# A change to a kernel

A Trainium2 kernel in raw Bass. Each change is traced through the code before it is run; then its result is given, and at the end why.

## The inputs

The reference program's inputs, by name, type and shape:

~~~text
x: float32 [3125, 128]
src: int32 [100000]
dst: int32 [100000]
edge_attr_128: float32 [100000, 128]
L0_gnn_W_in: float32 [128, 128]
L0_gnn_b_in: float32 [128]
L0_gnn_W_out: float32 [128, 128]
L0_gnn_b_out: float32 [128]
L0_gnn_W_root: float32 [128, 128]
L0_gnn_b_root: float32 [128]
L1_gnn_global_feat: float32 [1, 128]
L1_gnn_W_c: float32 [384, 128]
L1_gnn_b_c: float32 [128]
L1_gnn_W1: float32 [128, 128]
L1_gnn_b1: float32 [128]
L1_gnn_W2: float32 [128, 128]
L1_gnn_b2: float32 [128]
L1_gnn_W3: float32 [128, 128]
L1_gnn_b3: float32 [128]
L2_gnn_W: float32 [256, 128]
L2_gnn_b: float32 [128]
L2_gnn_gamma: float32 [128]
L2_gnn_beta: float32 [128]
~~~

## The kernel

This version passes the check below. Parts that the changes do not touch are left out, as marked.

~~~python
from contextlib import ExitStack
import numpy as np
import concourse.bass as bass
from concourse import mybir
ALU = mybir.AluOpType
ACT = mybir.ActivationFunctionType
AX = mybir.AxisListType
F32 = mybir.dt.float32
F16 = mybir.dt.float16
BF16 = mybir.dt.bfloat16
I32 = mybir.dt.int32
U32 = mybir.dt.uint32
P = 128
# ... lines 14 to 16 left out
LOW_SCALE = 4096.0
ALPHA = 0.1
STEPS = 10
QUAD = 4
BATCH = 40
ROWS_OF = 8
WINDOW = 20
BANKS = 4
HOTS = 6
HOTS_ACT = 3
KEY = 4096
ACCS = 4
SLICE = 512
LOW_BITS = 7
GROUP = 5
# ... lines 32 to 37 left out
        self.region, self.at = region, 0
# ... lines 39 to 46 left out
        self.eng, self.sem, self.base, self.n = eng, sem, 0, 0
    def done(self, ins):
        ins.then_inc(self.sem, 1)
        self.n += 1
        self.eng.wait_ge(self.sem, self.base + self.n)
    def total(self):
        return self.base + self.n
    def at(self, value):
        self.base, self.n = value, 0
def gnn_program(nc, t, out):
    N, D = t["x"].shape
    E = t["src"].shape[0]
    assert D == P
    NB = ceil_div(N, P)
    NP = NB * P
# ... lines 62 to 67 left out
    NWH = NWIN // 2
    TURNS = ceil_div(TILES, BATCH)
    WINDOWS = NWIN // TURNS
# ... lines 71 to 79 left out
    XW = 3 * P + 1
    XWP = XW + 1
    with ExitStack() as ctx:
# ... lines 83 to 85 left out
        def sem(name):
            assert name not in sem_names
            sem_names[name] = ctx.enter_context(nc.semaphore(name))
            return sem_names[name]
# ... lines 90 to 93 left out
        x2_d = dram("x_after_l1", [NP, P])
        x3_d = dram("x_after_l2", [NP, P])
        xs_d = dram("x_teleport", [NP, P])
        ranges_d = dram("window_ranges", [NWIN, 3], I32)
        A = sb("A", [P, NB, NP], F16)
        region = sb("region", [P, 12760], F32)
        ident = sb("ident", [P, P], F32)
        ident16 = sb("ident16", [P, P], F16)
        ones_row = sb("ones_row", [1, P], F32)
# ... lines 103 to 115 left out
        before = prep.take(NWH)
# ... lines 117 to 149 left out
        eparts = eparts_flat.rearrange("p (k w) -> p k w", k=NB)
        xall = eparts_flat.bitcast(F32).rearrange("p (k w) -> p k w", k=NB)
        g_a = xparts.rearrange("p k w -> p (k w)")[:, 0:NB * 2 * P].bitcast(F16).rearrange("p (k w) -> p k w", k=NB)
        g_b = eparts
        AT_all = r.take(3 * GROUP * P // 2)
        AT = [AT_all[:, i * GROUP * P // 2:(i + 1) * GROUP * P // 2].bitcast(F16) for i in range(3)]
        wts_all = r.take(8 * P)
        wts = [wts_all[:, i * P:(i + 1) * P] for i in range(8)]
        WoT, WiT, WrT, Wc1, Wc2, W1, W2, W3 = wts
        Wx, Wa, gamma_bc, beta_bc = wts[0:4]
        trQ = wts_all[:, 4 * P:6 * P]
        xs_ring = wts_all[:, 0:GROUP * P].rearrange("p (u f) -> p u f", u=GROUP)
        l1 = Carver(AT_all)
        trA, trB = l1.take(3 * P), l1.take(2 * P)
        b0_row, b3_row = l1.take(P), l1.take(P)
        Wc3 = trA[:, 0:P]
        xb, ea = r.take(P), r.take(P)
        mean_o, part_o, part_i, mean_i = r.take(P), r.take(P), r.take(P), r.take(P)
        ya, yc = r.take(P), r.take(P)
        x1 = [r.take(P) for _ in range(3)]
        sp_a, sp_r, hid1, hid2, comb, x2t = (r.take(P) for _ in range(6))
        ex, rest = r.take(P), r.take(P)
        mean_in = xall
        cols = r.take(6)
        gf_col, bc_col, b1_col, b2_col, c0_col = (cols[:, i:i + 1] for i in range(5))
        ln_sets = []
        for _ in range(2):
            st, mv, small = r.take(6), r.take(2), r.take(5)
# ... lines 178 to 183 stand in the diff
        has_in, dtmp, dtmp2 = r.take(NB), r.take(NB), r.take(NB)
        ps = ctx.enter_context(nc.psum_tensor("ps", [P, 8, SLICE], F32))
        ps_flat = ps[:, :, :].rearrange("p b c -> p (b c)")
        s_ids = sem("ids_loaded")
        s_idf = sem("id_rows_filled")
        s_const = sem("constants_made")
        s_zero = sem("zeros_made")
# ... lines 191 to 220 left out
        s_aggO = sem("agg_out_ready")
        s_rO, s_rI, s_pO, s_pI = sem("recip_out"), sem("recip_in"), sem("part_out"), sem("part_in")
        s_mO, s_mI = sem("mean_out_ready"), sem("mean_in_ready")
        s_st = [None] + [sem(f"l1_stage{i}") for i in range(1, 8)]
        s_tr1, s_tr3, s_comb = sem("turned1"), sem("turned3"), sem("combined_ready")
        s_x1, s_h1, s_h2 = sem("x1_ready"), sem("h1_ready"), sem("h2_ready")
        s_ya = sem("x_used")
# ... lines 228 to 233 left out
        s_mIc = sem("mean_in_copied")
        s_fence = sem("bank_wait_taken")
        s_conv = [sem(f"blocks_turned{j}") for j in range(GROUP)]
        s_convd = [sem(f"blocks_put_back{j}") for j in range(GROUP)]
        s_x2, s_x2st = sem("x2_ready"), sem("x2_stored")
        s_ehi, s_er, s_ep = sem("exp_high"), sem("exp_rest"), sem("exp_parts_ready")
        s_xl, s_eal = sem("x_block_loaded"), sem("attr_block_loaded")
        s_gb, s_gbe = sem("l2_rows_spread"), sem("l2_rows_taken")
        s_disv, s_dis0, s_dis = sem("degrees_ready"), sem("degree_rsqrt"), sem("coefficients_ready")
        s_pE, s_sE, s_ln = sem("exp_low_part"), sem("exp_sum_ready"), sem("log_ready")
# ... lines 244 to 249 stand in the diff
        s_g, s_acc = sem("state_blocks_ready"), sem("propagated_ready")
        s_xsl = [sem(f"teleport_loaded{u}") for u in range(GROUP)]
        s_o, s_ost = sem("out_block_ready"), sem("out_stored")
        block = ctx.enter_context(nc.Block())
        def windows_after(q, quads):
            return range(q * WINDOWS // quads, (q + 1) * WINDOWS // quads)
        def tiles_of(q, tiles):
            return min(QUAD, tiles - QUAD * q)
        def load_first(eng, w):
            return eng.value_load(tab[0:1, bass.ds(w * 3, 1)], min_val=0, max_val=TILES)
        def load_begin(eng, w):
            return eng.value_load(tab[0:1, bass.ds(w * 3 + 1, 1)], min_val=0, max_val=NWIN * TABLE)
        def load_end(eng, w):
            return eng.value_load(tab[0:1, bass.ds(w * 3 + 2, 1)], min_val=HOTS, max_val=NWIN * TABLE)
        def tile_of(v, first, begin):
            return nc.s_assert_within(v + first - begin, 0, TABLE - HOTS, skip_runtime_bounds_check_because=
# ... lines 266 to 271 stand in the diff
            for m in range(4):
                body(m, m % 3, True, m >= 1, m >= 2, m >= 3)
            start = ch.total() if ch else 0
            with eng.Fori(0, (NB - 4) // 3) as i:
                if ch:
                    ch.at(start + i * (3 * per_turn))
                for u in range(3):
                    body(i * 3 + (4 + u), (4 + u) % 3, True, True, True, True)
                assert not ch or ch.n == 3 * per_turn, ch.n
            if ch:
                ch.at(start + (NB - 4) * per_turn)
            for m in range(NB, NB + 3):
                body(m, m % 3, False, m - 1 < NB, m - 2 < NB, True)
        def ln_begin(eng, ch, k, src):
            st, mv, ve, rs0, rs1, rs2, rstd = ln_sets[k]
            ch.done(nc.vector.bn_stats(st, src))
            eng.sem_inc(s_stats, 1)
            ch.done(nc.vector.bn_aggr(mv, st))
            nc.vector.tensor_scalar(ve, mv[:, 1:2], LN_EPS, None, ALU.add).then_inc(s_var[k], 1)
        def ln_end(eng, ch, k, count):
            st, mv, ve, rs0, rs1, rs2, rstd = ln_sets[k]
            eng.wait_ge(s_rs[k], count)
            ch.done(nc.vector.tensor_tensor(rs1, rs0, rs0, ALU.mult))
            ch.done(nc.vector.tensor_scalar(rs2, rs1, ve, -0.5, ALU.mult, ALU.mult))
            ch.done(nc.vector.scalar_tensor_tensor(rstd, rs2, 1.5, rs0, ALU.add, ALU.mult))
            return mv[:, 0:1], rstd
        def ln_act(eng, ch, k, count):
            st, mv, ve, rs0, rs1, rs2, rstd = ln_sets[k]
            eng.wait_ge(s_var[k], count)
            ch.done(nc.scalar.activation(rs1, ve, ACT.Ln))
            nc.scalar.activation(rs0, rs1, ACT.Exp, scale=-0.5).then_inc(s_rs[k], 1)
        @block.sync
        def _(sp):
# ... lines 305 to 347 left out
            def load_x(c, first):
                if not first:
                    sp.wait_ge(s_ya, c)
                sp.dma_start(xb, xpad[bass.ds(c * P, P), :]).then_inc(s_xl, 16)
            def load_ea(c, first):
                if not first:
                    sp.wait_ge(s_st[3], c)
                sp.dma_start(ea, accs[0][bass.ds(c * P, P), :]).then_inc(s_eal, 16)
            def store_x2(c):
                sp.wait_ge(s_x2, c + 1)
                sp.dma_start(x2_d[bass.ds(c * P, P), :], x2t).then_inc(s_x2st, 16)
# ... lines 359 to 364 left out
            with sp.Fori(3, NB) as m:
# ... lines 366 to 369 left out
            for c in range(NB - 3, NB):
                store_x2(c)
            sp.wait_ge(s_st[7], NB)
            sp.wait_ge(s_ep, NB)
            for dst_, src_ in ((Wx, t["L2_gnn_W"][0:P, :]), (Wa, t["L2_gnn_W"][P:2 * P, :])):
                sp.dma_start(dst_, src_).then_inc(s_w2, 16)
# ... lines 376 to 395 stand in the diff
                sp.wait_ge(s_g, n + NB - GROUP + 1)
                sp.dma_start(xs_ring[:, u, :], src[bass.ds(row * P, P), :]).then_inc(s_xsl[u], 16)
            with sp.Fori(0, STEPS - 1) as s:
                with sp.Fori(0, NB // GROUP) as i:
                    for u in range(GROUP):
                        load_xs(s * NB + i * GROUP + u, u, xs_d, i * GROUP + u)
            with sp.Fori(0, NB // GROUP) as i:
                for u in range(GROUP):
                    load_xs((STEPS - 1) * NB + i * GROUP + u, u, x3_d, i * GROUP + u)
            sp.wait_ge(s_ost, 16 * NB)
        @block.gpsimd
        def _(pool):
# ... lines 408 to 437 left out
            pool.sem_inc(s_free, BATCH - ACCS)
            def scatter(D, tiles):
                for j in range(tiles):
# ... lines 441 to 445 left out
                    pool.sem_inc(s_free, 1)
                    pool.indirect_dma_start(out=accs[j % ACCS], out_offset=bass.IndirectOffsetOnAxis(rows[:, j:j + 1], 0),
                                            in_=ring[:, j, :], in_offset=None,
                                            compute_op=ALU.add).then_inc(s_accz[j % ACCS], 16)
# ... lines 450 to 455 left out
            pool.sem_inc(s_scat, 1)
            for k in range(1, ACCS):
# ... lines 458 to 460 left out
                pool.dma_start(own, other, max_dma_last_dim=6656, accum_op=ALU.add).then_inc(s_merge, 16)
            def copy_mean(m, first):
                pool.wait_ge(s_mI, m + 1)
                if not first:
                    pool.wait_ge(s_st[1], m)
                nc.gpsimd.tensor_copy(mean_i, mean_in[:, bass.ds(m, 1), :].rearrange("p a f -> p (a f)")).then_inc(s_mIc, 1)
# ... lines 467 to 470 left out
        def _(act):
            ch = Chain(act, s_act)
            nc.scalar.preload_act_table_set("natural_log_exp_and_others")
            act.sem_inc(s_ring, 2)
# ... lines 475 to 478 left out
            act.sem_inc(s_evac, BANKS)
            def low_one_hots(first, begin, end):
                with act.Fori(begin, end, HOTS) as v:
                    tile_ = tile_of(v, first, begin)
                    for a in range(0, HOTS, HOTS_ACT):
                        act.wait_ge(s_used, v + a + HOTS_ACT)
                        for u in range(a, a + HOTS_ACT):
                            last = nc.scalar.activation(hot_low[:, u, :], node_no, ACT.Abs,
                                                        bias=minus_low[:, bass.ds(tile_ + u, 1)])
                        last.then_inc(s_abs, HOTS_ACT)
                        act.wait_ge(s_abs, v + a + HOTS_ACT)
                        nc.scalar.activation(hot_low[:, a:a + HOTS_ACT, :], hot_low[:, a:a + HOTS_ACT, :], ACT.Relu,
                                             scale=-1.0, bias=1.0).then_inc(s_low, HOTS_ACT)
            def take_sums(D, q, n):
                act.wait_ge(s_sums, D * QUADS + q + 3)
                act.wait_ge(s_free, D * BATCH + QUAD * q + n)
                nc.scalar.activation(ring[:, QUAD * q:QUAD * q + n, :], ps[:, 4 + q % 2, 0:n * P],
                                     ACT.Copy).then_inc(s_ring, 1)
            def take_window(w, u, end):
                act.wait_ge(s_used, end + HOTS)
                nc.scalar.activation(A[:, :, bass.ds(w * WINDOW, WINDOW)],
                                     ps[:, u % BANKS, 0:NB * WINDOW].rearrange("p (b j) -> p b j", b=NB),
                                     ACT.Copy).then_inc(s_evac, 1)
            def turn(D, tiles):
                quads = ceil_div(tiles, QUAD)
                ends = [load_begin(act, D * WINDOWS)]
                for q in range(quads):
                    for u in windows_after(q, quads):
                        first = load_first(act, D * WINDOWS + u)
# ... lines 508 to 518 left out
            for k in range(0, NB, GROUP):
                nc.scalar.activation(xparts[:, k:k + GROUP, 0:P], xall[:, k:k + GROUP, :], ACT.Copy).then_inc(s_xhi, 1)
            for k in range(0, NB, GROUP):
                act.wait_ge(s_xr, k // GROUP + 1)
                nc.scalar.activation(xparts[:, k:k + GROUP, P:2 * P], xall[:, k:k + GROUP, :], ACT.Copy).then_inc(s_xmid, 1)
# ... lines 524 to 526 left out
            def l0_in(m, bank):
                act.wait_ge(s_rI, m + 1)
                nc.scalar.activation(part_i, ps[:, bank, P:2 * P], ACT.Copy, scale=rec_i).then_inc(s_pI, 1)
                for j in (0, 2, 4):
                    act.wait_ge(s_conv[j], m + 1)
                    nc.scalar.activation(A[:, GROUP * j:GROUP * (j + 1), bass.ds(m * P, P)], turned_blocks(2 + j),
                                         ACT.Copy).then_inc(s_convd[j], 1)
            with act.Fori(0, (NB - 1) // 2) as i:
                l0_in(i * 2, 0)
                l0_in(i * 2 + 1, 1)
            l0_in(NB - 1, 0)
            def softplus_act(stage, bank, bias, count, log_ready):
                act.wait_ge(s_st[stage], count)
                ch.done(nc.scalar.activation(sp_r, ps[:, bank, 0:P], ACT.Identity, bias=bias))
                ch.done(nc.scalar.activation(sp_a, sp_r, ACT.Abs))
                ch.done(nc.scalar.activation(sp_a, sp_a, ACT.Exp, scale=-1.0))
# ... lines 543 to 572 stand in the diff
            nc.scalar.activation(dis, dtmp2, ACT.Exp, scale=-0.5).then_inc(s_dis0, 1)
            act.wait_ge(s_gb, 1)
            nc.scalar.activation(gamma_bc, ps[:, 7, 0:P], ACT.Copy)
            nc.scalar.activation(beta_bc, ps[:, 7, P:2 * P], ACT.Copy).then_inc(s_gbe, 1)
# ... lines 577 to 611 stand in the diff
                ln_act(act, ch, 0, 2 * NB + c + 1)
                act.wait_ge(s_o, c + 1)
                act.dma_start(out[bass.ds(c * P, P), :], x2t).then_inc(s_ost, 16)
            ch.at(start + NB - 1)
            ln_act(act, ch, 0, 3 * NB)
            act.wait_ge(s_o, NB)
            act.dma_start(out[(NB - 1) * P:N, :], x2t[0:LAST, :]).then_inc(s_ost, 16)
        @block.vector
        def _(dve):
# ... lines 621 to 625 left out
            for f, i in ((srcf_rows, src_rows), (dstf_rows, dst_rows), (lowf_rows, low_rows), (keyf_rows, key_rows)):
                last = nc.vector.tensor_copy(f, i)
            last.then_inc(s_cast, 1)
# ... lines 629 to 632 left out
            for c in range(CH):
                nc.vector.tensor_scalar(diag_min[:, c, :], ident[:, :], dmin[:, c:c + 1], None, ALU.mult)
                last = nc.vector.tensor_scalar(diag_max[:, c, :], ident[:, :], dmax[:, c:c + 1], None, ALU.mult)
            last.then_inc(s_diag, 1)
# ... lines 637 to 660 left out
            nc.vector.tensor_scalar(length[b], length[b], ROUNDER, float(HOTS), ALU.subtract, ALU.mult).then_inc(s_len, 1)
            dve.wait_ge(s_base, 1)
            for h in range(2):
                nc.vector.tensor_copy(rng_i[b, h, 0:1], first_t[b, h:h + 1])
                nc.vector.tensor_copy(rng_i[b, h, 1:2], ps[b, 7, h:h + 1])
                last = nc.vector.tensor_tensor(rng_i[b, h, 2:3], ps[b, 7, h:h + 1], length[b, h:h + 1], ALU.add)
            last.then_inc(s_rng, 1)
# ... lines 668 to 671 left out
            def compare(D, q, n, more, w):
                first = end = None
# ... lines 674 to 680 left out
                if w is not None:
                    first = load_first(dve, w)
                dve.wait_ge(s_same, Q + 1)
                at = QUAD * (q % 2)
                for u in range(n):
                    last = nc.vector.tensor_tensor_reduce(same_before[:, u, :], sm[:, u, :], earlier, 1.0, 0.0,
# ... lines 687 to 689 left out
                if not more or q % 2:
# ... lines 691 to 698 left out
                    nc.vector.scalar_tensor_tensor(rows[:, a:a + m], srcs, float(CENTRE), shift[:, 0:m],
                                                   ALU.add, ALU.subtract).then_inc(s_idx, 1)
                return first, end
            def key_one_hots(w, first, begin, end):
                with dve.Fori(begin, end, HOTS) as v:
                    tile_ = tile_of(v, first, begin)
                    for u in range(HOTS):
                        dve.wait_ge(s_used, v + u + 1)
                        nc.vector.tensor_scalar(hot_key[:, u, :], window_key, edge_key[:, bass.ds(tile_ + u, 1)],
                                                minus_lo[:, bass.ds(w, 1)], ALU.subtract, ALU.is_equal).then_inc(s_oh, 1)
            def turn(D, tiles):
                quads = ceil_div(tiles, QUAD)
                begin = load_begin(dve, D * WINDOWS)
                for q in range(quads):
                    after = windows_after(q, quads)
                    first, end = compare(D, q, tiles_of(q, tiles), q < quads - 1, D * WINDOWS + after[0] if after else None)
                    for u in after:
                        if u != after[0]:
                            first, end = load_first(dve, D * WINDOWS + u), load_end(dve, D * WINDOWS + u)
# ... lines 718 to 730 left out
            for k in range(0, NB, GROUP):
                dve.wait_ge(s_xhi, k // GROUP + 1)
                nc.vector.tensor_tensor(xall[:, k:k + GROUP, :], xall[:, k:k + GROUP, :], xparts[:, k:k + GROUP, 0:P],
                                        ALU.subtract).then_inc(s_xr, 1)
            for k in range(0, NB, GROUP):
                dve.wait_ge(s_xmid, k // GROUP + 1)
                nc.vector.tensor_tensor(xparts[:, k:k + GROUP, 2 * P:3 * P], xall[:, k:k + GROUP, :],
                                        xparts[:, k:k + GROUP, P:2 * P], ALU.subtract).then_inc(s_xp, 1)
            dve.wait_ge(s_w, 16 * 17)
            ch.done(nc.vector.tensor_tensor(b0_row[0:1, :], bi_row[0:1, :], bo_row[0:1, :], ALU.add))
            nc.vector.scalar_tensor_tensor(b0_row[0:1, :], b0_row[0:1, :], 0.5, br_row[0:1, :],
                                           ALU.mult, ALU.add).then_inc(s_b0, 1)
            def degree_recip(bank, deg, m, dmx, rec, ready):
                ch.done(nc.vector.tensor_scalar(dmx, ps[:, bank, 3 * P:XW], 1.0, None, ALU.max))
                nc.vector.tensor_copy(deg[:, bass.ds(m, 1)], ps[:, bank, 3 * P:XW])
                ch.done(nc.vector.reciprocal(dmx, dmx))
                nc.vector.tensor_scalar(rec, dmx, 0.5, None, ALU.mult).then_inc(ready, 1)
            def mean(bank, rec, rec_ready, part, part_ready, dst_, count, ready):
                dve.wait_ge(rec_ready, count)
                dve.wait_ge(part_ready, count)
                ch.done(nc.vector.scalar_tensor_tensor(part, ps[:, bank, 2 * P:3 * P], rec, part, ALU.mult, ALU.add))
                nc.vector.scalar_tensor_tensor(dst_, ps[:, bank, 0:P], rec, part, ALU.mult, ALU.add).then_inc(ready, 1)
            def l0_in(m, bank):
# ... lines 754 to 757 left out
                for j in (1, 3):
                    dve.wait_ge(s_conv[j], m + 1)
                    nc.vector.tensor_copy(A[:, GROUP * j:GROUP * (j + 1), bass.ds(m * P, P)],
                                          turned_blocks(2 + j)).then_inc(s_convd[j], 1)
            start = ch.total()
            with dve.Fori(0, (NB - 1) // 2) as i:
                ch.at(start + i * 6)
                l0_in(i * 2, 0)
                l0_in(i * 2 + 1, 1)
                assert ch.n == 6
            ch.at(start + (NB - 1) // 2 * 6)
            l0_in(NB - 1, 0)
            def softplus_dve(count, log_ready, hid, ready):
                dve.wait_ge(log_ready, count)
# ... lines 772 to 793 stand in the diff
                    mean_, rstd = ln_end(dve, ch, 1, m - 2)
# ... lines 795 to 810 stand in the diff
            nc.vector.tensor_scalar(dtmp, deg_out, 1.0, None, ALU.max).then_inc(s_disv, 1)
            dve.wait_ge(s_dis0, 1)
            ch.done(nc.vector.tensor_tensor(c1_tab, dis, dis, ALU.mult))
            ch.done(nc.vector.tensor_tensor(c1_tab, c1_tab, dtmp, ALU.mult))
            ch.done(nc.vector.tensor_scalar(c1_tab, c1_tab, -0.5, 1.5, ALU.mult, ALU.add))
            ch.done(nc.vector.tensor_tensor(dis, dis, c1_tab, ALU.mult))
            ch.done(nc.vector.tensor_scalar(c2_tab, deg_out, 0.5, None, ALU.is_gt))
            ch.done(nc.vector.tensor_tensor(dis, dis, c2_tab, ALU.mult))
            ch.done(nc.vector.scalar_tensor_tensor(c1_tab, dis, 1.0 - ALPHA, dis, ALU.mult, ALU.mult))
            ch.done(nc.vector.tensor_scalar(c2_tab, dis, (1.0 - ALPHA) / G_SCALE, None, ALU.mult))
            ch.done(nc.vector.tensor_scalar(cx_tab, dis, ALPHA * G_SCALE, None, ALU.mult))
# ... lines 822 to 876 stand in the diff
                dve.wait_ge(s_xsl[u], turn * 16)
                ch.done(nc.vector.scalar_tensor_tensor(sp_a, ps[:, u, P:2 * P], coef, xs_ring[:, u, :], ALU.mult, ALU.add))
                ch.done(nc.vector.scalar_tensor_tensor(sp_r, ps[:, u, 0:P], coef, sp_a, ALU.mult, ALU.add))
                hi = dst_[:, bass.ds(m, 1), 0:P].rearrange("p a f -> p (a f)")
                lo = dst_[:, bass.ds(m, 1), P:2 * P].rearrange("p a f -> p (a f)")
                ch.done(nc.vector.tensor_copy(hi, sp_r))
                nc.vector.tensor_tensor(lo, sp_r, hi, ALU.subtract).then_inc(s_g, 1)
            def step(s, dst_):
                begin = ch.total()
                with dve.Fori(0, NB // GROUP) as i:
                    ch.at(begin + i * (3 * GROUP))
# ... lines 888 to 898 left out
            def last_block(n, u, m, turn, first):
# ... lines 900 to 905 left out
                dve.sem_inc(s_g, 1)
                ln_begin(dve, ch, 0, ya)
                mean_, rstd = ln_end(dve, ch, 0, 2 * NB + m + 1)
                if not first:
                    dve.wait_ge(s_ost, m * 16)
                nc.vector.tensor_scalar(x2t, ya, mean_, rstd, ALU.subtract, ALU.mult).then_inc(s_o, 1)
# ... lines 912 to 921 left out
        def _(pe):
            mm = nc.tensor.matmul
            pe.sem_inc(s_sums, 2)
            pe.sem_inc(s_used, HOTS)
            pe.wait_ge(s_cast, 1)
            pe.wait_ge(s_const, 1)
            for n, rws in enumerate((srcf_rows, lowf_rows, keyf_rows)):
                for c in range(CH):
                    at = 2 * n * SLICE + c * P
                    last = nc.tensor.transpose(ps_flat[:, at:at + P], rws[:, c, :], ident[:, :])
            last.then_inc(s_idT, 1)
            pe.wait_ge(s_diag, 1)
            pe.wait_ge(s_tabs, 1)
            for c in range(CH):
                mm(ps_flat[0:NWH, c * P:(c + 1) * P], ones_w, diag_min[:, c, :], start=True, stop=True)
                last = mm(ps_flat[0:NWH, 2 * SLICE + c * P:2 * SLICE + (c + 1) * P], ones_w, diag_max[:, c, :],
                          start=True, stop=True)
            last.then_inc(s_bc, 1)
# ... lines 940 to 942 left out
            mm(ps[0:NWH, 7, 1:2], ones_w[0:NWH, :], length[0:NWH, 0:1], start=False, stop=True).then_inc(s_base, 1)
            pe.wait_ge(s_tab, 16)
            def spread_rows(D, q, n):
                for u in range(n):
                    w = src_c[:, bass.ds(D * BATCH + QUAD * q + u, 1)].to_broadcast([P, P])
                    last = mm(ps[:, 6 + q % 2, u * P:(u + 1) * P], w, ident16[:, :], start=True, stop=True)
                last.then_inc(s_rowb, 1)
            def sum_tiles(D, q, n):
# ... lines 951 to 953 left out
                for u in range(n):
                    last = mm(ps[:, 4 + q % 2, u * P:(u + 1) * P], same[:, q % 2, u, :], attr[:, q % 2, u, :],
                              start=True, stop=True)
                last.then_inc(s_sums, 1)
            def window(w, u, begin, end):
                bank = ps[:, u % BANKS, 0:NB * WINDOW]
# ... lines 960 to 988 left out
            mm(ps[:, 7, 0:1], Wc3, gf_col, start=True, stop=True).then_inc(s_c0p, 1)
# ... lines 990 to 992 left out
            def l0_in(m, bank, wait):
                if wait:
                    pe.wait_ge(s_mI, m - 1)
                for k in range(NB):
                    last = mm(ps[:, bank, 0:XW], A[:, k, bass.ds(m * P, P)], xparts[:, k, 0:XW], start=k == 0, stop=k == NB - 1)
                last.then_inc(s_L0I, 1)
                for j in range(GROUP):
                    if not (isinstance(m, int) and m == 0):
                        pe.wait_ge(s_convd[j], m)
                        pe.sem_inc(s_fence, 1)
                    for k in range(GROUP):
                        last = nc.tensor.transpose(turned_blocks(2 + j)[:, k, :], A[:, GROUP * j + k, bass.ds(m * P, P)],
                                                   ident16[:, :])
                    last.then_inc(s_conv[j], 1)
# ... lines 1007 to 1015 left out
            def block_of(m, k):
                return A[:, bass.ds(m, 1), k * P:(k + 1) * P].rearrange("p a n -> p (a n)")
            def l01(m, res, do_o, do_a, do_b, do_c):
                def out_products(ks):
                    for k in ks if do_o else ():
                        last = mm(ps[:, res, 0:XW], block_of(m, k), xparts[:, k, 0:XW], start=k == 0, stop=k == NB - 1)
# ... lines 1022 to 1034 stand in the diff
                    nc.tensor.transpose(ps[:, 5, 0:P], x1[(res + 1) % 3], ident[:, :])
                    nc.tensor.transpose(ps[:, 5, P:2 * P], ea, ident[:, :]).then_inc(s_st[3], 1)
                if do_c:
                    pe.wait_ge(s_h1, m - 2)
# ... lines 1039 to 1045 stand in the diff
                    mm(o, trA[:, 0:P], WoT, start=True, stop=False)
# ... lines 1047 to 1065 stand in the diff
            mm(ps[:, 7, P:2 * P], ones_row[:, :], bet_row[0:1, :], start=True, stop=True).then_inc(s_gb, 1)
            pe.wait_ge(s_ep, NB)
            pe.wait_ge(s_gbe, 1)
            def turn_group(m, j):
                for k in range(GROUP):
# ... lines 1071 to 1113 stand in the diff
                        m = i * GROUP + u
                        pe.wait_ge(s_g, s * NB + NB - 1)
                        pe.wait_ge(s_g, s * NB + i * GROUP + u + NB - GROUP + 1)
                        for k in range(NB):
                            if k == NB - 1:
                                pe.wait_ge(s_g, s * NB + NB)
                            last = mm(ps[:, u, 0:2 * P], block_of(m, k), g[:, k, :], start=k == 0,
                                      stop=k == NB - 1)
                        last.then_inc(s_acc, 1)
            with pe.Fori(0, STEPS // 2) as h:
                step(h * 2, g_a)
# ... lines 1125 to 1145 left out
~~~

## The check

Each version is built for the chip and then run in the instruction-level simulator with its race detector on. The run must end, and the outputs must be finite and agree with the reference within bounds. A version can fail by a data race, a semaphore race, a deadlock, NaN or inf, wrong values, a read of memory that it has not written, or a refusal by the build. The simulator fills memory that was never written with NaN and refuses most reads of bytes that still belong to an earlier tile. The race detector takes semaphore waits and drains, with what follows from them, as order. Queue order serves between TensorE's matmuls and transposes, except in the row-tile case below; on another engine it does not order a compute instruction's write after an earlier compute instruction's read, whatever the distance. It also counts as data races, when nothing orders them, two engines on one PSUM bank and 32-partition quadrant, reads included; two matmuls from different row tiles of one tiling mode into one bank and quadrant; and two Pool instructions in which different Q7 cores both read or both write the same 16 partitions, the cores being counted from each operand's start partition. A wait on an engine's compute instruction covers its earlier compute instructions. Most reads of SBUF or PSUM bytes last written under another tensor's name are refused, padding included.

## Change 1, to the kernel above

~~~diff
--- before.py
+++ after.py
@@ -178,6 +178,7 @@
             ln_sets.append((st, mv, *(small[:, i:i + 1] for i in range(5))))
         rec_o, rec_i, dmx_o, dmx_i = r.take(1), r.take(1), r.take(1), r.take(1)
         bi_row, bo_row, br_row = comb, sp_a, sp_r
+        xb2, xs2 = (xb, ea), (x2t, mean_i)
         gam_row, bet_row, bl_row = hid1, ya, hid2
         c1_tab, c2_tab, cx_tab, dis = r.take(NB), r.take(NB), r.take(NB), r.take(NB)
         deg_out, deg_in = r.take(NB), r.take(NB)
@@ -244,6 +245,7 @@
         s_aggL = sem("logsumexp_ready")
         s_T2, s_I2 = sem("adj_transposed_l2"), sem("exp_group_done")
         s_Te2 = [sem(f"adj_transposed_taken_l2_{j}") for j in range(GROUP)]
+        s_nrm = sem("l2_product_used")
         s_q1, s_q2, s_trq = sem("l2_turned"), sem("l2_product"), sem("l2_turned_taken")
         s_x2l, s_x2u = sem("x2_block_loaded"), sem("x2_block_used")
         s_x3, s_x3st, s_xs, s_xsst = sem("x3_ready"), sem("x3_stored"), sem("teleport_ready"), sem("teleport_stored")
@@ -266,6 +268,20 @@
                                       "a window's visits are of the tiles first .. first + end - begin - 1")
         def turned_psum(j):
             return ps[:, 2 + j % 3, :].bitcast(F16)[:, 0:GROUP * P]
+        def pipeline_l2(eng, ch, body, per_turn):
+            for m in range(3):
+                body(m, m % 2, True, m >= 1, m >= 2)
+            start = ch.total() if ch else 0
+            with eng.Fori(0, (NB - 3) // 2) as i:
+                if ch:
+                    ch.at(start + i * (2 * per_turn))
+                for u in range(2):
+                    body(i * 2 + (3 + u), (3 + u) % 2, True, True, True)
+                assert not ch or ch.n == 2 * per_turn, ch.n
+            if ch:
+                ch.at(start + (NB - 3) * per_turn)
+            for m in range(NB, NB + 2):
+                body(m, m % 2, False, m == NB, True)
         def turned_blocks(bank):
             return ps[:, bank, :].bitcast(F16)[:, 0:GROUP * P].rearrange("p (k n) -> p k n", k=GROUP)
         def pipeline(eng, ch, body, per_turn):
@@ -376,20 +392,24 @@
             for dst_, src_ in ((gam_row, "L2_gnn_gamma"), (bet_row, "L2_gnn_beta"), (bl_row, "L2_gnn_b")):
                 sp.dma_start(dst_[0:1, :], t[src_].rearrange("(a n) -> a n", a=1)).then_inc(s_w2, 16)
             sp.wait_ge(s_x2st, 16 * NB)
-            def load_x2(c, first):
-                if not first:
-                    sp.wait_ge(s_x2u, c)
-                sp.dma_start(xb, x2_d[bass.ds(c * P, P), :]).then_inc(s_x2l, 16)
-            def store_x3(c):
+            def load_x2(c, par):
+                if not (isinstance(c, int) and c < 2):
+                    sp.wait_ge(s_x2u, c - 1)
+                sp.dma_start(xb2[par], x2_d[bass.ds(c * P, P), :]).then_inc(s_x2l, 16)
+            def store_x3(c, par):
                 sp.wait_ge(s_x3, c + 1)
-                sp.dma_start(x3_d[bass.ds(c * P, P), :], x1[0]).then_inc(s_x3st, 16)
+                sp.dma_start(x3_d[bass.ds(c * P, P), :], x1[par]).then_inc(s_x3st, 16)
                 sp.wait_ge(s_xs, c + 1)
-                sp.dma_start(xs_d[bass.ds(c * P, P), :], x2t).then_inc(s_xsst, 16)
-            load_x2(0, True)
-            with sp.Fori(1, NB) as c:
-                load_x2(c, False)
-                store_x3(c - 1)
-            store_x3(NB - 1)
+                sp.dma_start(xs_d[bass.ds(c * P, P), :], xs2[par]).then_inc(s_xsst, 16)
+            for c in range(3):
+                load_x2(c, c % 2)
+            store_x3(0, 0)
+            with sp.Fori(0, (NB - 3) // 2) as i:
+                for u in range(2):
+                    load_x2(i * 2 + (3 + u), (3 + u) % 2)
+                    store_x3(i * 2 + (1 + u), (1 + u) % 2)
+            for c in range(NB - 2, NB):
+                store_x3(c, c % 2)
             sp.wait_ge(s_x3st, 16 * NB)
             sp.wait_ge(s_xsst, 16 * NB)
             def load_xs(n, u, src, row):
@@ -543,30 +563,30 @@
                 nc.scalar.activation(sp_a, sp_a, ACT.Ln, bias=1.0).then_inc(log_ready, 1)
             def l01(m, res, do_o, do_a, do_b, do_c):
                 if do_a:
-                    act.wait_ge(s_st[1], m)
-                    nc.scalar.activation(trA, ps[:, 3, 0:3 * P], ACT.Copy).then_inc(s_tr1, 1)
+                    act.wait_ge(s_rO, m)
+                    nc.scalar.activation(part_o, ps[:, (res + 2) % 3, P:2 * P], ACT.Copy, scale=rec_o).then_inc(s_pO, 1)
                 if do_b:
                     act.wait_ge(s_st[3], m - 1)
                     nc.scalar.activation(trB, ps[:, 5, 0:2 * P], ACT.Copy).then_inc(s_tr3, 1)
                 if do_c:
                     softplus_act(6, 7, b2_col, m - 2, s_sp2)
+                if do_a:
+                    act.wait_ge(s_st[1], m)
+                    nc.scalar.activation(trA, ps[:, 3, 0:3 * P], ACT.Copy).then_inc(s_tr1, 1)
                 if do_b:
                     act.wait_ge(s_st[4], m - 1)
                     nc.scalar.activation(comb, ps[:, 6, 0:P], ACT.Identity, bias=c0_col).then_inc(s_comb, 1)
-                if do_a:
-                    ln_act(act, ch, 0, m)
+                if do_c:
+                    ln_act(act, ch, 1, m - 2)
                 if do_b:
                     softplus_act(5, 6, b1_col, m - 1, s_sp1)
-                if do_c:
-                    ln_act(act, ch, 1, m - 2)
-                if do_o:
-                    act.wait_ge(s_rO, m + 1)
-                    nc.scalar.activation(part_o, ps[:, res, P:2 * P], ACT.Copy, scale=rec_o).then_inc(s_pO, 1)
                 if do_c:
                     act.wait_ge(s_x2, m - 2)
                     ch.done(nc.scalar.activation(ex, x2t, ACT.Exp))
                     nc.scalar.activation(eparts[:, bass.ds(m - 3, 1), 0:P].rearrange("p a f -> p (a f)"), ex, ACT.Copy,
                                          scale=EXP_SCALE).then_inc(s_ehi, 1)
+                if do_a:
+                    ln_act(act, ch, 0, m)
             pipeline(act, ch, l01, 9)
             act.wait_ge(s_disv, 1)
             ch.done(nc.scalar.activation(dtmp2, dtmp, ACT.Ln))
@@ -577,35 +597,31 @@
             def take_turned(m, j, first):
                 act.wait_ge(s_T2, m * GROUP + j + 1)
                 if not (first and j < 3):
-                    act.wait_ge(s_I2, m * GROUP + {0: -1, 2: -2, 4: 2}[j])
+                    act.wait_ge(s_I2, m * GROUP + {0: -1, 1: 0, 2: -2, 4: 2}[j])
                 nc.scalar.activation(AT[j % 3], turned_psum(j), ACT.Copy).then_inc(s_Te2[j], 1)
-            def l2(m, big, chain, first=False):
-                c = m - 1
+            def l2(m, par, big, one, two):
+                first = isinstance(m, int) and m == 0
+                if one:
+                    act.wait_ge(s_I2, m * GROUP)
+                    nc.scalar.activation(part_i, ps[:, 1 - par, P:2 * P], ACT.Copy, scale=1.0 / LOW_SCALE).then_inc(s_pE, 1)
                 if big:
                     take_turned(m, 0, first)
-                if chain:
-                    act.wait_ge(s_I2, m * GROUP)
-                    nc.scalar.activation(part_i, ps[:, 1, P:2 * P], ACT.Copy, scale=1.0 / LOW_SCALE).then_inc(s_pE, 1)
+                    take_turned(m, 1, first)
+                if one:
                     act.wait_ge(s_sE, m)
                     nc.scalar.activation(part_o, ex, ACT.Ln, scale=1.0 / EXP_SCALE).then_inc(s_ln, 1)
+                if two:
+                    ln_act(act, ch, 0, NB + m - 1)
                 if big:
                     take_turned(m, 2, first)
-                if chain:
+                if one:
                     act.wait_ge(s_q1, m)
                     nc.scalar.activation(trQ, ps[:, 5, 0:2 * P], ACT.Copy).then_inc(s_trq, 1)
+                if two:
+                    ln_act(act, ch, 1, NB + m - 1)
                 if big:
                     take_turned(m, 4, first)
-                if chain:
-                    ln_act(act, ch, 0, NB + c + 1)
-                    ln_act(act, ch, 1, NB + c + 1)
-            l2(0, True, False, True)
-            start = ch.total()
-            with act.Fori(1, NB) as m:
-                ch.at(start + (m - 1) * 2)
-                l2(m, True, True)
-                assert ch.n == 2
-            ch.at(start + (NB - 1) * 2)
-            l2(NB, False, True)
+            pipeline_l2(act, ch, l2, 2)
             start = ch.total()
             with act.Fori(0, NB - 1) as c:
                 ch.at(start + c)
@@ -772,22 +788,18 @@
                 nc.vector.scalar_tensor_tensor(hid, sp_r, 0.0, sp_a, ALU.max, ALU.add).then_inc(ready, 1)
             def l01(m, res, do_o, do_a, do_b, do_c):
                 c = m - 3
+                if do_a:
+                    bank = (res + 2) % 3
+                    dve.wait_ge(s_aggO, m)
+                    degree_recip(bank, deg_out, m - 1, dmx_o, rec_o, s_rO)
+                    mean(bank, rec_o, s_rO, part_o, s_pO, mean_o, m, s_mO)
                 if do_c:
                     softplus_dve(m - 2, s_sp2, hid2, s_h2)
-                if do_a:
-                    dve.wait_ge(s_st[2], m)
-                    ch.done(nc.vector.tensor_tensor(ya, ps[:, 4, 0:P], xb, ALU.add))
-                    dve.sem_inc(s_ya, 1)
-                    ln_begin(dve, ch, 0, ya)
-                if do_c:
                     dve.wait_ge(s_st[7], m - 2)
                     dve.wait_ge(s_x1, m - 2)
                     ch.done(nc.vector.tensor_tensor(yc, ps[:, 7, 0:P], x1[res], ALU.add))
                     dve.sem_inc(s_y2, 1)
                     ln_begin(dve, ch, 1, yc)
-                if do_a:
-                    mean_, rstd = ln_end(dve, ch, 0, m)
-                    nc.vector.tensor_scalar(x1[(res + 2) % 3], ya, mean_, rstd, ALU.subtract, ALU.mult).then_inc(s_x1, 1)
                 if do_b:
                     softplus_dve(m - 1, s_sp1, hid1, s_h1)
                 if do_c:
@@ -795,16 +807,20 @@
                     if not (isinstance(m, int) and m == 3):
                         dve.wait_ge(s_x2st, c * 16)
                     nc.vector.tensor_scalar(x2t, yc, mean_, rstd, ALU.subtract, ALU.mult).then_inc(s_x2, 1)
-                if do_o:
-                    dve.wait_ge(s_aggO, m + 1)
-                    degree_recip(res, deg_out, m, dmx_o, rec_o, s_rO)
-                    mean(res, rec_o, s_rO, part_o, s_pO, mean_o, m + 1, s_mO)
+                if do_a:
+                    dve.wait_ge(s_st[2], m)
+                    ch.done(nc.vector.tensor_tensor(ya, ps[:, 4, 0:P], xb, ALU.add))
+                    dve.sem_inc(s_ya, 1)
+                    ln_begin(dve, ch, 0, ya)
                 if do_c:
                     dve.wait_ge(s_ehi, m - 2)
                     hi = eparts[:, bass.ds(c, 1), 0:P].rearrange("p a f -> p (a f)")
                     lo = eparts[:, bass.ds(c, 1), P:2 * P].rearrange("p a f -> p (a f)")
                     ch.done(nc.vector.scalar_tensor_tensor(rest, ex, EXP_SCALE, hi, ALU.mult, ALU.subtract))
                     nc.vector.tensor_scalar(lo, rest, LOW_SCALE, None, ALU.mult).then_inc(s_ep, 1)
+                if do_a:
+                    mean_, rstd = ln_end(dve, ch, 0, m)
+                    nc.vector.tensor_scalar(x1[(res + 2) % 3], ya, mean_, rstd, ALU.subtract, ALU.mult).then_inc(s_x1, 1)
             pipeline(dve, ch, l01, 16)
             dve.wait_ge(s_ep, NB)
             ch.done(nc.vector.tensor_scalar(has_in, deg_in, 0.5, None, ALU.is_gt))
@@ -822,55 +838,44 @@
             nc.vector.tensor_scalar(dtmp, dis, G_SCALE, None, ALU.mult).then_inc(s_dis, 1)
             dve.wait_ge(s_dis, 1)
             dve.wait_ge(s_gbe, 1)
-            def take_turned(m, j, first):
-                dve.wait_ge(s_T2, m * GROUP + j + 1)
-                if not (first and j < 3):
-                    dve.wait_ge(s_I2, m * GROUP + {1: 0, 3: 1}[j])
-                nc.vector.tensor_copy(AT[j % 3], turned_psum(j)).then_inc(s_Te2[j], 1)
-            def l2(m, big, chain, first=False):
-                c = m - 1
-                if chain:
+            def l2(m, par, big, one, two):
+                if one:
                     dve.wait_ge(s_pE, m)
-                    ch.done(nc.vector.tensor_tensor(ex, ps[:, 1, 0:P], part_i, ALU.add))
-                    nc.vector.tensor_scalar(ex, ex, 1e-6, None, ALU.max).then_inc(s_sE, 1)
+                    nc.vector.scalar_tensor_tensor(ex, ps[:, 1 - par, 0:P], 1e-6, part_i, ALU.max, ALU.add).then_inc(s_sE, 1)
+                product = ps[:, 6 + par, 0:P]
+                if two:
+                    dve.wait_ge(s_q2, m - 1)
+                    ln_begin(dve, ch, 0, product)
+                if one:
                     dve.wait_ge(s_ln, m)
-                    nc.vector.tensor_scalar(mean_o, part_o, has_in[:, bass.ds(c, 1)], None, ALU.mult).then_inc(s_aggL, 1)
-                if big:
-                    take_turned(m, 1, first)
-                    take_turned(m, 3, first)
-                if chain:
-                    dve.wait_ge(s_q2, m)
-                    ch.done(nc.vector.tensor_copy(ya, ps[:, 6, 0:P]))
-                    ln_begin(dve, ch, 0, ya)
-                    mean_, rstd = ln_end(dve, ch, 0, NB + c + 1)
-                    ch.done(nc.vector.tensor_scalar(ya, ya, mean_, rstd, ALU.subtract, ALU.mult))
-                    ch.done(nc.vector.tensor_tensor(ya, ya, gamma_bc, ALU.mult))
-                    ch.done(nc.vector.tensor_tensor(ya, ya, beta_bc, ALU.add))
-                    ch.done(nc.vector.scalar_tensor_tensor(yc, ya, 0.0, xb, ALU.max, ALU.add))
+                    nc.vector.tensor_scalar(mean_o, part_o, has_in[:, bass.ds(m - 1, 1)], None, ALU.mult).then_inc(s_aggL, 1)
+                if two:
+                    ch.done(nc.vector.scalar_tensor_tensor(ya, product, ln_sets[0][1][:, 0:1], gamma_bc,
+                                                           ALU.subtract, ALU.mult))
+                    dve.sem_inc(s_nrm, 1)
+                    mean_, rstd = ln_end(dve, ch, 0, NB + m - 1)
+                    ch.done(nc.vector.scalar_tensor_tensor(ya, ya, rstd, beta_bc, ALU.mult, ALU.add))
+                    ch.done(nc.vector.scalar_tensor_tensor(yc, ya, 0.0, xb2[par], ALU.max, ALU.add))
                     dve.sem_inc(s_x2u, 1)
                     ln_begin(dve, ch, 1, yc)
-                    mean_, rstd = ln_end(dve, ch, 1, NB + c + 1)
-                    if not (isinstance(m, int) and m == 1):
-                        dve.wait_ge(s_x3st, c * 16)
-                        dve.wait_ge(s_xsst, c * 16)
-                    nc.vector.tensor_scalar(x1[0], yc, mean_, rstd, ALU.subtract, ALU.mult).then_inc(s_x3, 1)
-                    dve.wait_ge(s_x3, m)
-                    nc.vector.tensor_scalar(x2t, x1[0], cx_tab[:, bass.ds(c, 1)], None, ALU.mult).then_inc(s_xs, 1)
-                    hi = g_a[:, bass.ds(c, 1), 0:P].rearrange("p a f -> p (a f)")
-                    lo = g_a[:, bass.ds(c, 1), P:2 * P].rearrange("p a f -> p (a f)")
-                    ch.done(nc.vector.tensor_scalar(sp_r, x1[0], dtmp[:, bass.ds(c, 1)], None, ALU.mult))
-                    ch.done(nc.vector.tensor_copy(hi, sp_r))
-                    nc.vector.tensor_tensor(lo, sp_r, hi, ALU.subtract).then_inc(s_g, 1)
-            K2 = 1 + 1 + 5 + 4 + 5 + 2
-            l2(0, True, False, True)
-            l2(1, True, True)
-            start = ch.total()
-            with dve.Fori(2, NB) as m:
-                ch.at(start + (m - 2) * K2)
-                l2(m, True, True)
-                assert ch.n == K2, ch.n
-            ch.at(start + (NB - 2) * K2)
-            l2(NB, False, True)
+                if big:
+                    dve.wait_ge(s_T2, m * GROUP + 4)
+                    dve.wait_ge(s_I2, m * GROUP + 1)
+                    nc.vector.tensor_copy(AT[0], turned_psum(3)).then_inc(s_Te2[3], 1)
+                if two:
+                    mean_, rstd = ln_end(dve, ch, 1, NB + m - 1)
+                    if not (isinstance(m, int) and m == 2):
+                        dve.wait_ge(s_x3st, m * 16 - 32)
+                        dve.wait_ge(s_xsst, m * 16 - 32)
+                    nc.vector.tensor_scalar(x1[par], yc, mean_, rstd, ALU.subtract, ALU.mult).then_inc(s_x3, 1)
+                    dve.wait_ge(s_x3, m - 1)
+                    nc.vector.tensor_scalar(xs2[par], x1[par], cx_tab[:, bass.ds(m - 2, 1)], None, ALU.mult).then_inc(s_xs, 1)
+                    hi = g_a[:, bass.ds(m - 2, 1), 0:P].rearrange("p a f -> p (a f)")
+                    lo = g_a[:, bass.ds(m - 2, 1), P:2 * P].rearrange("p a f -> p (a f)")
+                    first = dtmp[:, bass.ds(m - 2, 1)]
+                    ch.done(nc.vector.tensor_scalar(hi, x1[par], first, None, ALU.mult))
+                    nc.vector.scalar_tensor_tensor(lo, x1[par], first, hi, ALU.mult, ALU.subtract).then_inc(s_g, 1)
+            pipeline_l2(dve, ch, l2, 14)
             def step_block(n, u, m, dst_, turn):
                 coef = c1_tab[:, bass.ds(m, 1)]
                 dve.wait_ge(s_acc, n + 1)
@@ -1022,13 +1027,6 @@
                     if do_o and ks[-1] == NB - 1:
                         last.then_inc(s_aggO, 1)
                 out_products(range(0, 6))
-                if do_a:
-                    pe.wait_ge(s_mO, m)
-                    pe.wait_ge(s_xl, m * 16)
-                    nc.tensor.transpose(ps[:, 3, 0:P], mean_o, ident[:, :])
-                    pe.wait_ge(s_mIc, m)
-                    nc.tensor.transpose(ps[:, 3, P:2 * P], mean_i, ident[:, :])
-                    nc.tensor.transpose(ps[:, 3, 2 * P:3 * P], xb, ident[:, :]).then_inc(s_st[1], 1)
                 if do_b:
                     pe.wait_ge(s_x1, m - 1)
                     pe.wait_ge(s_eal, (m - 1) * 16)
@@ -1039,7 +1037,27 @@
                     if not (isinstance(m, int) and m == 3):
                         pe.wait_ge(s_y2, m - 3)
                     mm(ps[:, 7, 0:P], W2, hid1, start=True, stop=True).then_inc(s_st[6], 1)
-                out_products(range(6, 15))
+                out_products(range(6, 11))
+                if do_a:
+                    pe.wait_ge(s_mO, m)
+                    pe.wait_ge(s_xl, m * 16)
+                    nc.tensor.transpose(ps[:, 3, 0:P], mean_o, ident[:, :])
+                    pe.wait_ge(s_mIc, m)
+                    nc.tensor.transpose(ps[:, 3, P:2 * P], mean_i, ident[:, :])
+                    nc.tensor.transpose(ps[:, 3, 2 * P:3 * P], xb, ident[:, :]).then_inc(s_st[1], 1)
+                if do_b:
+                    pe.wait_ge(s_tr3, m - 1)
+                    mm(ps[:, 6, 0:P], Wc1, trB[:, 0:P], start=True, stop=False)
+                    mm(ps[:, 6, 0:P], Wc2, trB[:, P:2 * P], start=False, stop=True).then_inc(s_st[4], 1)
+                out_products(range(11, 16))
+                if do_c:
+                    pe.wait_ge(s_h2, m - 2)
+                    mm(ps[:, 7, 0:P], hid2, W3, start=True, stop=False)
+                    mm(ps[:, 7, 0:P], ones_row[:, :], b3_row[0:1, :], start=False, stop=True).then_inc(s_st[7], 1)
+                if do_b:
+                    pe.wait_ge(s_comb, m - 1)
+                    mm(ps[:, 6, 0:P], W1, comb, start=True, stop=True).then_inc(s_st[5], 1)
+                out_products(range(16, 20))
                 if do_a:
                     pe.wait_ge(s_tr1, m)
                     o = ps[:, 4, 0:P]
@@ -1047,19 +1065,7 @@
                     mm(o, trA[:, P:2 * P], WiT, start=False, stop=False)
                     mm(o, trA[:, 2 * P:3 * P], WrT, start=False, stop=False)
                     mm(o, ones_row[:, :], b0_row[0:1, :], start=False, stop=True).then_inc(s_st[2], 1)
-                if do_b:
-                    pe.wait_ge(s_tr3, m - 1)
-                    mm(ps[:, 6, 0:P], Wc1, trB[:, 0:P], start=True, stop=False)
-                    mm(ps[:, 6, 0:P], Wc2, trB[:, P:2 * P], start=False, stop=True).then_inc(s_st[4], 1)
-                if do_c:
-                    pe.wait_ge(s_h2, m - 2)
-                    mm(ps[:, 7, 0:P], hid2, W3, start=True, stop=False)
-                    mm(ps[:, 7, 0:P], ones_row[:, :], b3_row[0:1, :], start=False, stop=True).then_inc(s_st[7], 1)
-                out_products(range(15, 21))
-                if do_b:
-                    pe.wait_ge(s_comb, m - 1)
-                    mm(ps[:, 6, 0:P], W1, comb, start=True, stop=True).then_inc(s_st[5], 1)
-                out_products(range(21, NB))
+                out_products(range(20, NB))
             pipeline(pe, None, l01, 0)
             pe.wait_ge(s_w2, 16 * 5)
             mm(ps[:, 7, 0:P], ones_row[:, :], gam_row[0:1, :], start=True, stop=True)
@@ -1071,43 +1077,43 @@
                     last = nc.tensor.transpose(turned_psum(j)[:, k * P:(k + 1) * P],
                                                A[:, GROUP * j + k, bass.ds(m * P, P)], ident16[:, :])
                 last.then_inc(s_T2, 1)
-            def exp_group(m, j):
+            def exp_group(m, par, j):
                 pe.wait_ge(s_Te2[j], m + 1)
                 for k in range(GROUP):
                     kk = GROUP * j + k
-                    last = mm(ps[:, 1, 0:2 * P], AT[j % 3][:, k * P:(k + 1) * P], eparts[:, kk, :], start=kk == 0,
+                    last = mm(ps[:, par, 0:2 * P], AT[j % 3][:, k * P:(k + 1) * P], eparts[:, kk, :], start=kk == 0,
                               stop=kk == NB - 1)
                 last.then_inc(s_I2, 1)
-            def l2(m, big, chain):
-                I = lambda j: exp_group(m, j)
+            def l2(m, par, big, one, two):
+                I = lambda j: exp_group(m, par, j)
                 T = lambda j: turn_group(m, j)
                 if big:
                     T(0)
                     T(1)
-                if chain:
+                    I(0)
+                    T(2)
+                if one:
                     pe.wait_ge(s_aggL, m)
                     pe.wait_ge(s_x2l, m * 16)
-                    nc.tensor.transpose(ps[:, 5, 0:P], xb, ident[:, :])
+                    nc.tensor.transpose(ps[:, 5, 0:P], xb2[1 - par], ident[:, :])
                     nc.tensor.transpose(ps[:, 5, P:2 * P], mean_o, ident[:, :]).then_inc(s_q1, 1)
                 if big:
-                    I(0)
-                    T(2)
                     I(1)
                     T(3)
                     I(2)
+                if one:
+                    pe.wait_ge(s_trq, m)
+                    if not (isinstance(m, int) and m < 3):
+                        pe.wait_ge(s_nrm, m - 2)
+                    o = ps[:, 7 - par, 0:P]
+                    mm(o, trQ[:, 0:P], Wx, start=True, stop=False)
+                    mm(o, trQ[:, P:2 * P], Wa, start=False, stop=False)
+                    mm(o, ones_row[:, :], bl_row[0:1, :], start=False, stop=True).then_inc(s_q2, 1)
+                if big:
                     T(4)
-                if chain:
-                    pe.wait_ge(s_trq, m)
-                    mm(ps[:, 6, 0:P], trQ[:, 0:P], Wx, start=True, stop=False)
-                    mm(ps[:, 6, 0:P], trQ[:, P:2 * P], Wa, start=False, stop=False)
-                    mm(ps[:, 6, 0:P], ones_row[:, :], bl_row[0:1, :], start=False, stop=True).then_inc(s_q2, 1)
-                if big:
                     I(3)
                     I(4)
-            l2(0, True, False)
-            with pe.Fori(1, NB) as m:
-                l2(m, True, True)
-            l2(NB, False, True)
+            pipeline_l2(pe, None, l2, 0)
             def step(s, g):
                 with pe.Fori(0, NB // GROUP) as i:
                     for u in range(GROUP):
~~~

### Trace

1. Hunks in order.
 - New names `xb2 = (xb, ea)`, `xs2 = (x2t, mean_i)` and semaphore `s_nrm`.
 - New helper `pipeline_l2`.
 - SP: `load_x2`/`store_x3` over two buffers; semaphores `s_x2l`, `s_x2u`, `s_x3st`, `s_xsst`.
 - ACT `l01`: `part_o` moves from `do_o` to `do_a`, with other steps reordered. ACT `l2`: takes turned group 1 and reads banks 0/1 in turn.
 - DVE `l01`: the out mean moves to `do_a`. DVE `l2`: products read from banks 6/7, takes group 3 only, fused arithmetic.
 - PE `l01`: reordered between slices of the products. PE `l2`: banks 0/1 and 6/7 alternate.

2. Trips. `eparts_flat` groups and `out_products(range(20, NB))` agree with NB = 5*GROUP = 25. `pipeline_l2` runs m = 0, 1, 2, then eleven double turns 3..24, then 25 (one, two) and 26 (two). Parity `(3 + u) % 2` is m % 2. The DVE chain counts 2+1+3+1+1+2+3+1 = 14 and ACT counts 2, as passed. In `l01` DVE still makes 16 and ACT 9.

3. Does the moved mean leave a product bank exposed? At trip m, DVE reads bank (m+2)%3, block m-1, after `s_aggO >= m`. PE refills that bank at trip m+2. PE at trip m waits `s_mO >= m`, whose increment follows ACT's and DVE's reads. `mean_o` is overwritten at m only after DVE's `s_st[2] >= m-1`, which follows the transposes of m-1. Closed.

4. `sp_a`/`sp_r` serve both softplus calls. ACT writes them for stage 5 after `ln_act(act, ch, 1, m - 2)`, whose `s_var[1]` comes from DVE after it read them for `hid2`. The next stage 6 waits `s_st[6]`, behind PE's `s_h1`, behind the other read. Closed.

5. `l01` PSUM. Bank 3: PE waited `s_tr1` at m-1. Bank 4: `s_mO >= m` follows DVE's read of m-1. Bank 5: `s_tr3`. Bank 6: `s_tr3 >= m-1` is an ACT increment later than the stage 5 read, and `s_comb` guards the second write. Bank 7: `s_y2`, then `s_h2`. Each bank is guarded.

6. Can `l01` block? ACT: part_o, trB, stage 6, trA, comb, ln 1, stage 5, exp, ln 0. PE: st3, st6, st1, st4, st7, st5, st2. `s_st[7]` needs `s_h2`, from stage 6, already past; DVE then supplies `s_var[1]`; `s_st[5]` needs comb, already past; `s_st[2]` needs trA, already past. No cycle is visible. SP's loop lines 366 to 369 are left out.

7. `l2` turned groups. PE order is T0 T1 I0 T2 I1 T3 I2 T4 I3 I4. AT[0] is last read by I3 of m-1, count 5m-1; AT[1] by I4, 5m; AT[2] by I2, 5m-2. Group 3 needs I0, 5m+1; group 4 needs I1, 5m+2. The dictionary and DVE's wait hold exactly these. Banks 2, 3, 4 are each rewritten only after the matching `s_Te2` wait. Closed.

8. Banks 0/1. PE writes par while ACT and DVE read 1-par. Refilling needs ACT's read (before its `s_Te2[0]` at the next trip) and DVE's (before `s_aggL`, waited by PE). Banks 6/7: PE at m writes 7-par, last read by DVE at m-1, whose `s_nrm` count is m-2; PE waits `s_nrm >= m-2` from m = 3. DVE at m reads 6+par after `s_q2 >= m-1`, the right block. `bn_stats` and `scalar_tensor_tensor` take one PSUM tensor each, legal on VectorE.

9. Arithmetic. The floor is now applied to the high part before adding the low part: an empty sum still gives 1e-6, otherwise at most a small difference. The normalization is the same product in another order, and lo = x1*first - hi is the same split.

10. Stores. DVE at m waits `s_x3st >= 16m-32`, every store through block m-3, before making block m-2. So only one store per semaphore is in flight. At m = 3 the value is 16, supplied by `store_x3(0, 0)`. Closed without deadlock.

11. Loads, first trips. `if not (isinstance(c, int) and c < 2)` skips the wait for c = 0 and c = 1. SP therefore issues load 0 into `xb` and load 1 into `ea` back to back, both with `.then_inc(s_x2l, 16)`. PE at m = 1 waits `pe.wait_ge(s_x2l, m * 16)`, value 16, then transposes `xb2[0]`. Is 16 certainly load 0? The Trainium skill's DMA page says that completion is not FIFO per issuing engine, and that when two in-flight DMAs share one semaphore, early engine completions of the second can fill the count of the first. So part of load 0 plus part of load 1 can reach 16 while `xb` is incomplete.

12. Does a later wait repair it? Nothing between the two issues waits for load 0. At m = 2 PE wants 32. Load 2 waits `s_x2u >= 1`, from DVE's trip 2 after `yc`. That path needs `s_q2 >= 1` from PE's trip 1, `s_x2l >= 16` with it, and ACT's `s_rs`; none needs PE's wait for 32. Load 2's increments can thus also meet the wait for 32. At a middle trip m = 10, load 10 needs `s_x2u >= 9`, from DVE's trip 10, unordered with PE's wait for 160. The defect recurs.

13. Was it there before? The old `load_x2(c)` waited `s_x2u >= c`, so load c followed the use of block c-1 and one load was in flight. The new wait c-1 is right for overwriting the buffer (block c-2 is done), yet it lets two loads share a count. `s_xsl`, by contrast, has one semaphore per slot.

14. Remaining buffers. `part_i`, `part_o`, `ex`, `trQ` and `mean_o` are rewritten only after `s_I2`, `s_sE`, `s_ln`, `s_q1` and `s_q2`. `mean_i` is rewritten at m = 3, long after Pool's copies and PE's reads. `xs_ring` over the weights is filled after `s_x3st >= 16*NB`. In `l2`, the ACT waits follow in the order DVE and PE supply them: take 2 needs I0, trQ needs `s_ln`, take 4 needs q2, which needs trQ; no cycle.

15. Weighing. Banks, counts and ordering of data close. The one fault found is `s_x2l`: two loads in flight on one counting semaphore with intermediate waits, first met by PE at m = 1. It does not depend on an unlucky schedule for a detector that asks which increments can meet a wait. Uncertainty remains over whether loads issued from one queue are taken as ordered there. The forecast is a semaphore race on `s_x2l`.

Verdict before the run: it fails with a semaphore race (chance of passing: 30 in 100).

### Result

The version failed with a semaphore race.

~~~text
SemaphoreRace: PE (I-10434) waits for semaphore $215 x2_block_loaded >= 16, which can be met by SP (I-301) (incremented it to 16) and also by SP (I-302) (incremented it to 32): on hardware the wait may pass after either.
~~~

## Trying a fix

Step 11 found this fault. I-301 and I-302 are `load_x2(0, 0)` and `load_x2(1, 1)`, issued back to back on $215 `x2_block_loaded`, and PE's I-10434 is its wait for 16 at m = 1. Each buffer needs its own semaphore and count.

~~~diff
--- before.py
+++ after.py
@@ -248,5 +248,5 @@
         s_nrm = sem("l2_product_used")
         s_q1, s_q2, s_trq = sem("l2_turned"), sem("l2_product"), sem("l2_turned_taken")
-        s_x2l, s_x2u = sem("x2_block_loaded"), sem("x2_block_used")
+        s_x2l, s_x2u = [sem(f"x2_block_loaded{u}") for u in range(2)], sem("x2_block_used")
         s_x3, s_x3st, s_xs, s_xsst = sem("x3_ready"), sem("x3_stored"), sem("teleport_ready"), sem("teleport_stored")
         s_g, s_acc = sem("state_blocks_ready"), sem("propagated_ready")
@@ -396,5 +396,5 @@
                 if not (isinstance(c, int) and c < 2):
                     sp.wait_ge(s_x2u, c - 1)
-                sp.dma_start(xb2[par], x2_d[bass.ds(c * P, P), :]).then_inc(s_x2l, 16)
+                sp.dma_start(xb2[par], x2_d[bass.ds(c * P, P), :]).then_inc(s_x2l[par], 16)
             def store_x3(c, par):
                 sp.wait_ge(s_x3, c + 1)
@@ -1095,5 +1095,5 @@
                 if one:
                     pe.wait_ge(s_aggL, m)
-                    pe.wait_ge(s_x2l, m * 16)
+                    pe.wait_ge(s_x2l[1 - par], (m + par) * 8)
                     nc.tensor.transpose(ps[:, 5, 0:P], xb2[1 - par], ident[:, :])
                     nc.tensor.transpose(ps[:, 5, P:2 * P], mean_o, ident[:, :]).then_inc(s_q1, 1)
~~~

PE's wait becomes 16, 16, 32, 32 and ends at 208, thirteen loads of the even buffer. Load c + 2 shares a semaphore with load c but waits `s_x2u >= c + 1`, which follows PE's wait for load c through `s_q2`. The two-buffer overlap stays. The new risks are one more semaphore and the count formula; a second fault in the reordered `l01` or `l2` may also have been hidden. A pass is more likely than not. Chance of passing: 82 in 100.

The patched version passed the check.

The run confirms that one semaphore per buffer, with the count `(m + par) * 8`, passes the whole check; the patched version was not run on a chip. The patch cures the fault and keeps two loads in flight, giving up only one more semaphore. Its three hunks were tested together, so none is proven alone. That I-301 and I-302 are loads 0 and 1 is a reading of the code, not the message's words.

## Why change 1 failed

The rule that decides the case is in the Trainium skill's DMA page: a DMA's 16 increments come from engines that finish independently, so two in-flight DMAs on one semaphore can reach 16 before the first has landed.

Before the change, `sp.wait_ge(s_x2u, c)` protected the count as well as the buffer.

A chip would be exposed too: PE could transpose a partly loaded block. The page reports such stale partitions on trn2 for this pattern; this kernel was not run there.

The trace in hindsight. Step 11 decided it, and it holds. Step 12 rightly showed recurrence: load 10 needs `s_x2u >= 9`, from DVE's trip 10, unordered with the wait for 160. Step 13 named the protection that was lost.

The result settles step 15's doubt: issue from one queue is not taken as order between the loads' increments. The pass of the patched version supports steps 3 to 10 and 14 under the check only. Step 6 left SP's loop open, since its lines are left out. No second fault showed.

To carry over. When a single-buffered DMA load is made double-buffered, recheck the completion semaphore as well as the buffer-reuse wait: if two loads on one semaphore can be in flight while a consumer waits for an intermediate count, that wait is at fault, and giving each buffer its own semaphore and its own count is one cure, the one used here.
